# A change to a kernel

A Trainium2 kernel in raw Bass. Each change is traced through the code before it is run; then its result is given, and at the end why.

## The inputs

From the reference program:

~~~python
kernel_name = 'mk_adaln_ffn_d1_seqx_r4_e3c43f'
~~~

The reference program's inputs, by name, type and shape:

~~~text
x: float32 [16, 256, 512]
cond_2048: float32 [16, 512]
L0_cond_W_emb: float32 [512, 1024]
L0_cond_b_emb: float32 [1024]
L0_cond_g_norm: float32 [512]
L0_cond_W_qkv: float32 [512, 1536]
L0_cond_g_q: float32 [32]
L0_cond_g_k: float32 [32]
L0_cond_W_out: float32 [512, 512]
L0_ffn_w_fc: float32 [2048, 512]
L0_ffn_w_proj: float32 [512, 2048]
~~~

## The kernel

This version passes the check below. Parts that the changes do not touch are left out, as marked.

~~~python
from contextlib import ExitStack
import concourse.bass as bass
from concourse import mybir
F32 = mybir.dt.float32
F16 = mybir.dt.float16
BF16 = mybir.dt.bfloat16
ACT = mybir.ActivationFunctionType
ALU = mybir.AluOpType
AX = mybir.AxisListType.X
P = 128
B, N, D = 16, 256, 512
HEADS = 16
DH = D // HEADS
F = 4 * D
TT = N // P
KT = D // P
FT = F // P
HPG = P // DH
GROUPS = HEADS // HPG
QKV_W = 3 * D
EPS = 1e-6
# ... lines 22 to 27 left out
LO_Q, HI_Q, HI_K, LO_K = range(4)
V_SCALE = 16.0
WO_SCALE = 16.0
# ... lines 31 to 34 left out
Y_SCALE = V_SCALE * WO_SCALE
PIECES = [(0, 0), (0, 1), (1, 0), (1, 1)]
MSX_UNIT, MAX_TURN_UNIT = 2, 4
# ... lines 38 to 40 left out
QKV = [[("qkv", n, k) for k in range(KT)] for n in range(4)]
V = [[("v", t, k) for k in range(KT)] for t in range(TT)]
PROJ0, PROJ1 = [[("proj", t, e) for e in range(UNITS)] for t in range(TT)]
FILLER = [QKV[1][0:2], QKV[1][2:4], PROJ1[0:2], PROJ1[2:4],
          PROJ1[4:5], QKV[2][0:2], QKV[2][2:4], PROJ1[5:6],
          QKV[3][0:2], QKV[3][2:4], PROJ1[6:7], PROJ1[7:8],
          V[0][0:3], PROJ0[0:2], V[0][3:4], []]
# ... lines 48 to 55 stand in the diff
HSQ_UNIT = {2: 0, 4: 1, 6: 2}
HSQ_AT = {2: (3,), 4: (4,), 5: (5,), 8: (6,), 9: (7,)}
SUMS_BEFORE = {0: [("h", n) for n in range(1, UNITS)], 7: [("q", n) for n in range(1, 5)],
# ... lines 59 to 71 stand in the diff
def nth(b, per, k):
    return b * per + k
def tile_no(t):
    return TT - t
def live(b):
    return b is not None and not (isinstance(b, int) and b < 0)
def stages(i):
    if not isinstance(i, int):
        return i - 2, i - 1, i, i + 1, i + 2
    return tuple(b if 0 <= b < B else None for b in range(i - 2, i + 3))
def first(b):
    return isinstance(b, int) and b == 0
def filler(i, h):
# ... lines 85 to 96 stand in the diff
    if isinstance(i, int):
        return sum(len(turn_uses(j)) for j in range(-2, i))
    return (i - 1) * FULL + turn_base(1)
def turn(i, use):
    return turn_base(i) + turn_uses(i if isinstance(i, int) else 1).index(use)
def adaln_ffn_kernel(nc, x, xT, condT, w_emb, b_emb, g_norm, g_qk, w_qkv, w_out, w_fcT, w_projT, out):
    with ExitStack() as ctx:
# ... lines 104 to 111 left out
        wo_hi = sb("wo_hi", [P, KT, D], F16)
        wo_lo = sb("wo_lo", [P, KT, D], F16)
        fc_t = sb("fc_t", [P, KT, F], F16)
        proj_t = sb("proj_t", [P, FT, D], F16)
# ... lines 116 to 118 left out
        half = sb("half", [P, HEADS])
# ... lines 120 to 136 left out
        colsum = sb("colsum", [P, D])
        xT_sb = sb("xT_sb", [P, KT, N])
        xtok = sb("xtok", [P, TT, D])
        xres = sb("xres", [P, TT, D])
        junk = sb("junk", [P, D], BF16)
        ssx = sb("ssx", [P, TT])
        msx = sb("msx", [P, TT])
        rx = sb("rx", [P, TT])
# ... lines 145 to 149 left out
        qkn = sb("qkn", [P, 2, D])
# ... lines 151 to 167 left out
        xn1 = sb("xn1", [P, TT, D])
# ... lines 169 to 181 left out
        res = sb("res", [P, D])
        u = xT_sb
        emb_raw = stk[:, :, :, :].rearrange("p h a n -> p (h a n)").bitcast(F32)
        fc_raw = fc_t[:, :, :].rearrange("p k n -> p (k n)").bitcast(F32)
        hs_raw = hs[:, :, :, :].rearrange("p a u n -> p (a u n)").bitcast(F32)
        proj_raw = proj_t[:, :, :].rearrange("p k n -> p (k n)").bitcast(F32)
# ... lines 188 to 194 stand in the diff
        T = bank("T")
        FB = [bank("F0"), bank("F1")]
        YT = [T, FB[1]]
        SB = [bank("SA"), bank("SB")]
# ... lines 199 to 207 left out
        ld_xtok = sem("ld_xtok")
# ... lines 209 to 222 left out
        wq_l = sem("wq_l")
        wo_i = sem("wo_i")
        wo_h = sem("wo_h")
        s_abs = sem("s_abs")
        s_tot = sem("s_tot")
        s_gam = sem("s_gam")
        s_thr = sem("s_thr")
        s_round = sem("s_round")
        s_cut = sem("s_cut")
# ... lines 232 to 242 left out
        ssx_r = sem("ssx_r")
# ... lines 244 to 264 left out
        msx_r = sem("msx_r")
# ... lines 266 to 280 left out
        rx_r = sem("rx_r")
# ... lines 282 to 285 left out
        x_t = x.rearrange("b (t p) f -> b p t f", p=P)
        out_t = out.rearrange("b (t p) f -> b p t f", p=P)
        def run(engine, iteration, qkv_weights, first_weights, last_weights):
            iteration(-2)
            qkv_weights()
            iteration(-1)
            first_weights()
            iteration(0)
            last_weights()
            iteration(1)
            iteration(2)
            with engine.Fori(3, B - 2) as i:
                iteration(i)
            iteration(B - 2)
            iteration(B - 1)
            iteration(B)
            iteration(B + 1)
        def piece_bank(b, n):
            return SB[n - 2] if first(b) and n >= 2 else QB[n % 2]
        def nothing():
# ... lines 306 to 309 left out
        def _(sp):
            for dst, src in ((cond_sb[:, :, :], condT.rearrange("(k p) b -> p k b", p=P)),
                             (bemb_sb[:, :], b_emb), (gn_sb[:, :], g_norm), (gqk_sb[:, :], g_qk)):
                sp.dma_start(dst, src).then_inc(ld_const, 16)
            for k in range(KT):
                sp.dma_start(emb_raw[:, k * 2 * D:(k + 1) * 2 * D], w_emb[k * P:(k + 1) * P, :]).then_inc(ld_emb[k], 16)
            def fc_weights(ks):
                for k in ks:
                    sp.dma_start(ffn_raw[0][k], w_fcT[k * P:(k + 1) * P, :]).then_inc(ld_fc[k], 16)
            def proj_weights(ks):
# ... lines 320 to 336 stand in the diff
                    if live(pre - 1):
                        sp.wait_ge(xlo_r, nth(pre - 1, KT, KT))
# ... lines 339 to 347 stand in the diff
                if late is not None:
                    sp.wait_ge(out_r, nth(late, TT, TT))
                    sp.dma_start(out_t[late], xres[:, :, :]).then_inc(st_out, 16)
                if ffn is not None:
                    if live(ffn - 1):
                        sp.wait_ge(st_out, nth(ffn - 1, 16, 16))
                    sp.dma_start(xres[:, :, :], x_t[ffn]).then_inc(ld_xres, 16)
                if qkv is not None:
                    sp.wait_ge(unturned, turn(i, ("piece", 3)) + 1)
                    if att is not None:
                        sp.wait_ge(s_done, nth(att, HEADS, HEADS))
                    else:
                        sp.wait_ge(emb_done, 1)
                    for j in range(HPG):
                        src, dst = slice(DH * j, DH * j + DH), slice(GROUPS * j, GROUPS * j + GROUPS)
                        for w in range(2):
                            sp.dma_start(stk[0:DH, dst, w, :], qkT[src, :, HI_Q + w, :]).then_inc(dma_stk[j], 16)
                        for c, first in ((1, LO_Q), (2, HI_Q)):
                            sp.dma_start(stk[DH * c:DH * c + DH, dst, :, :], qkT[src, :, first:first + 3:2, :]
                                         ).then_inc(dma_stk[j], 16)
            iteration(-2)
            for w in range(3):
# ... lines 370 to 376 stand in the diff
            with sp.Fori(3, B - 2) as i:
                iteration(i)
            for i in range(B - 2, B + 2):
                iteration(i)
            sp.wait_ge(st_out, nth(B - 1, 16, 16))
        @block.gpsimd
        def _(pool):
# ... lines 384 to 389 left out
            pool.memset(half[:, :], -0.5).then_inc(c_pool, 1)
            pool.memset(magic[:, :], MAGIC).then_inc(c_pool, 1)
            pool.memset(sq[:, :, :, DH:DH + 1], EPS * QKV_SCALE ** 2).then_inc(c_pool, 1)
# ... lines 393 to 398 left out
            def iteration(i):
                late, ffn, att, qkv, pre = stages(i)
                if ffn is not None:
                    for t in range(TT):
                        pool.wait_ge(var1_r, nth(ffn, TT, t + 1))
                        pool.tensor_tensor(rs1[:, t:t + 1], var1[:, t:t + 1], half[:, 0:1], ALU.pow
                                           ).then_inc(rs1_r, 1)
                def add_h(n):
# ... lines 407 to 409 left out
                    pool.tensor_tensor(acc[:, 0, :], hg[:, 0, :] if n == 1 else acc[:, 0, :], hg[:, n, :], ALU.add
                                       ).then_inc(sumh_r, 1)
                def add_q(n):
# ... lines 413 to 415 left out
                    pool.tensor_tensor(acc[:, 1, :], hq[:, 0, :] if n == 1 else acc[:, 1, :], hq[:, n, :], ALU.add
                                       ).then_inc(sumq_r, 1)
                if ffn is not None:
                    if live(ffn - 1):
# ... lines 420 to 426 left out
                for h in range(HEADS):
                    if ffn is not None and att is not None:
                        for kind, n in SUMS_BEFORE.get(h, []):
                            if kind == "h":
# ... lines 431 to 444 stand in the diff
            run(pool, iteration, nothing, first_weights, nothing)
        @block.tensor
        def _(pe):
# ... lines 448 to 450 left out
            for k in range(KT):
                pe.wait_ge(ld_emb[k], 16)
                for n in range(2):
                    mm = pe.matmul(FB[n][0:B, :], cond_sb[:, k, :], w_emb_sb[:, k, n * D:(n + 1) * D],
# ... lines 455 to 461 left out
            def weight_sums(w):
                pe.wait_ge(s_abs, 4 * (w + 1))
                pe.matmul(FB[w][:, 0:4], ones[:, :], parts[:, w, :], start=True, stop=True).then_inc(s_tot, 1)
# ... lines 465 to 470 left out
            def split_mm(dst, x_hi, x_lo, w_hi, w_lo, first, last):
                pe.matmul(dst, x_hi, w_hi, start=first, stop=False)
                pe.matmul(dst, x_hi, w_lo, start=False, stop=False)
                return pe.matmul(dst, x_lo, w_hi, start=False, stop=last)
            def qkv_mm(dst, t, n, k):
                return split_mm(dst, xn_hi[:, k, t * P:(t + 1) * P], xn_lo[:, k, t * P:(t + 1) * P],
                                wq_hi[:, k, n * D:(n + 1) * D], wq_lo[:, k, n * D:(n + 1) * D],
                                k == 0, k == KT - 1)
            def iteration(i):
                late, ffn, att, qkv, pre = stages(i)
                def open_turn(use):
                    before = turn(i, use)
                    if not (isinstance(before, int) and before == 0):
                        pe.wait_ge(unturned, before)
                def value_proj(t, k):
                    if k == 0 and first(qkv):
                        pe.wait_ge(wq_l, 3)
                    if k == 0:
                        pe.wait_ge(qkn_r, nth(qkv, 4, (1 if first(qkv) else 3) + t))
# ... lines 490 to 515 left out
                def group_max(g):
                    if g == 0:
                        pe.wait_ge(qkhi_r, nth(att, 4, 4))
                        pe.wait_ge(vlo_r, nth(att, TT, TT))
                        if live(att - 1):
                            pe.wait_ge(o_r, nth(att - 1, GROUPS, GROUPS))
                        if ffn is not None and live(ffn - 1):
                            pe.wait_ge(res_r, nth(ffn - 1, TT, 1))
                        elif ffn is not None:
                            pe.wait_ge(s_gam, 3)
# ... lines 526 to 538 left out
                def scores(h):
                    if h < GROUPS:
                        pe.wait_ge(dma_stk[h], nth(att, 16 * ROW_COPIES, 16 * ROW_COPIES))
                    if h == 0:
                        pe.wait_ge(dma_m, nth(att, 16, 16))
                        if isinstance(att, int) and att == 0:
# ... lines 545 to 553 left out
                def values(h):
# ... lines 555 to 558 left out
                    if j == 0 and (g > 0 or live(att - 1)):
# ... lines 560 to 569 left out
                def heads_turn(g):
                    pe.wait_ge(o_r, nth(att, GROUPS, g + 1))
                    open_turn(("heads", g))
# ... lines 573 to 575 left out
                def between(item):
                    kind, n, c = item
                    if kind == "qkv" and qkv is not None:
# ... lines 579 to 581 left out
                        if c == 0:
                            if first(qkv):
                                pe.wait_ge(wq_l, w + 1)
# ... lines 585 to 591 left out
                    if kind == "proj" and ffn is not None:
                        if isinstance(ffn, int) and ffn == 0:
# ... lines 594 to 598 left out
                    if kind == "v" and qkv is not None:
                        value_proj(n, c)
                if ffn is not None:
                    pe.wait_ge(unturned, turn_base(i) - 1)
                    if isinstance(ffn, int) and ffn == 0:
                        pe.wait_ge(wo_h, 2)
                    for t, k in [(0, k) for k in range(KT - 1)] + [(1, 0), (0, KT - 1)] + [(1, k) for k in range(1, KT)]:
# ... lines 606 to 611 left out
                        mm = split_mm(SB[t][:, :], oT_hi[:, k, t * P:(t + 1) * P], oT_lo[:, k, t * P:(t + 1) * P],
                                      wo_hi[:, k, :], wo_lo[:, k, :], k == 0, k == KT - 1)
# ... lines 614 to 634 left out
                for n in range(UNITS):
# ... lines 636 to 650 left out
                        group_max(3)
                    if n == MAX_TURN_UNIT and att is not None:
                        pe.wait_ge(max_r, nth(att, HEADS, HEADS))
                        open_turn(("max", 0))
# ... lines 655 to 667 stand in the diff
                        weight_sums(0)
                    for item in filler(i, h):
# ... lines 670 to 676 stand in the diff
                        for k in range(KT):
                            mm = pe.transpose(T[:, k * P:(k + 1) * P], qkn[:, n % 2, k * P:(k + 1) * P], ident[:, :])
                        mm.then_inc(turned, 1)
                    if kind == "rms" and pre is not None:
                        pe.wait_ge(rx_r, nth(pre, 1, 1))
                        open_turn(("rms", 0))
                        for t in range(TT):
                            mm = pe.matmul(T[:, t * P:(t + 1) * P], rx[:, t:t + 1].to_broadcast([P, P]),
                                           ident[:, :], start=True, stop=True)
                        mm.then_inc(turned, 1)
                    if kind == "heads" and att is not None:
                        heads_turn(n)
                    if kind == "stats" and ffn is not None:
# ... lines 690 to 696 left out
                for item in END:
                    if isinstance(item, tuple):
                        if not first(qkv):
                            between(item)
                    elif att is not None:
                        values(item)
                if att is not None:
                    heads_turn(GROUPS - 1)
# ... lines 705 to 719 stand in the diff
                act.wait_ge(s_thr, 2 * (w + 1))
                act.wait_ge(s_abs, 4 * w + 4)
                act.activation(ffn_raw[w][k], ffn_raw[w][k], ACT.Identity, bias=magic[:, 0:1],
                               scale=inv[:, w:w + 1]).then_inc(s_round, 1)
            def iteration(i):
                late, ffn, att, qkv, pre = stages(i)
                if qkv is not None:
                    act.wait_ge(cur_s_r, nth(qkv, 1, 1))
                    if live(qkv - 1):
                        act.wait_ge(vproj_done, nth(qkv - 1, TT, TT))
                    act.wait_ge(unturned, turn(i - 1, ("rms", 0)) + 1)
# ... lines 731 to 736 stand in the diff
                        act.activation(xn1[:, t, :], SB[t][:, :], ACT.Identity, bias=nb1[:, t:t + 1],
                                       scale=rs1[:, t:t + 1]).then_inc(xn1_r, 1)
                if ffn is not None:
                    for t in range(TT):
                        act.wait_ge(turned, turn(i, ("y", t)) + 1)
                        if live(ffn - 1) and t == 0:
# ... lines 743 to 745 left out
                if pre is not None:
                    act.wait_ge(ld_xtok, nth(pre, 16, 16))
                    if live(pre - 1):
                        act.wait_ge(msx_r, nth(pre - 1, 1, 1))
                    for t in range(TT):
                        if t or live(pre - 1):
                            act.wait_ge(ssx_r, nth(pre, TT, t) if t else nth(pre - 1, TT, TT))
                        act.activation(junk[:, :], xtok[:, t, :], ACT.Square, accum_out=ssx[:, t:t + 1]
                                       ).then_inc(ssx_r, 1)
                if ffn is not None:
                    act.preload_act_table(ACT.Gelu)
# ... lines 757 to 766 stand in the diff
                            act.wait_ge(hlo_r, nth(ffn - 1, UNITS, UNITS))
                            act.wait_ge(sumh_r, nth(ffn - 1, UNITS - 1, UNITS - 1))
                        act.activation(hg[:, n, :], FB[(n + 1) % 2][:, :], ACT.Gelu, scale=g_fc16[:, 0:1]
                                       ).then_inc(gelu_r, 1)
                        act.wait_ge(gelu_r, nth(ffn, UNITS, n + 1))
                        if live(ffn - 1) and n == 0:
                            act.wait_ge(proj_done, nth(ffn - 1, TT, TT))
                        act.activation(hs[:, 0, n, :], hg[:, n, :], ACT.Identity, scale=g_inv[:, 0:1]
                                       ).then_inc(hhi_r, 1)
                        if att is None:
                            square_hidden(ffn, n)
# ... lines 778 to 787 stand in the diff
                        act.activation(src, src, ACT.Exp, scale=LOGIT_SCALE).then_inc(p32_r, 1)
                        if h > BEHIND:
                            act.wait_ge(pv_done, nth(att, HEADS, h - BEHIND))
                        elif live(att - 1):
                            act.wait_ge(pv_done, nth(att - 1, HEADS, HEADS))
                        act.wait_ge(p32_r, nth(att, HEADS, h + 1))
                        act.activation(p_hi[:, h % (BEHIND + 1), :, :].rearrange("p k n -> p (k n)"), src, ACT.Copy
                                       ).then_inc(phi_r, 1)
# ... lines 796 to 802 stand in the diff
                    if qkv is not None and h in square_at(qkv):
                        n = square_at(qkv)[h]
                        act.wait_ge(qk_done, nth(qkv, 4, n + 1))
                        if n >= 2 or live(qkv - 1):
                            act.wait_ge(ssq_r, nth(qkv, 4, n - 1) if n >= 2 else nth(qkv - 1, 4, 3 + n))
                        act.activation(sq[:, n % 2, :, 0:DH],
                                       piece_bank(qkv, n)[:, :].rearrange("p (h d) -> p h d", h=HEADS),
# ... lines 810 to 816 stand in the diff
                        if n == 0 and live(qkv - 1):
                            for j in range(HPG):
                                act.wait_ge(dma_stk[j], nth(qkv - 1, 16 * ROW_COPIES, 16 * ROW_COPIES))
                        act.activation(qkT[:, :, (HI_Q, HI_K)[w], t * P:(t + 1) * P], T[:, :].rearrange("p (k n) -> p k n", k=KT),
                                       ACT.Identity, scale=g_k[:, 0:1] if w else 1.0).then_inc(qkhi_r, 1)
                    if kind == "heads" and att is not None:
# ... lines 823 to 829 left out
            def square_hidden(b, n):
                if live(b - 1) and n == 0:
                    act.wait_ge(sumq_r, nth(b - 1, UNITS - 1, UNITS - 1))
                act.activation(hq[:, n, :], hg[:, n, :], ACT.Square).then_inc(hsq_r, 1)
            def value_hi(b, t):
                act.wait_ge(vproj_done, nth(b, TT, t + 1))
                if live(b - 1):
                    act.wait_ge(pv_done, nth(b - 1, HEADS, HEADS))
                act.activation(v_hi[:, t, :, 0:DH], QB[t][:, :].rearrange("p (h d) -> p h d", h=HEADS),
                               ACT.Copy, scale=V_SCALE / QKV_SCALE).then_inc(vhi_r, 1)
            def heads_hi(i, att, g):
                act.wait_ge(turned, turn(i, ("heads", g)) + 1)
                if live(att - 1) and g == 0:
# ... lines 843 to 858 stand in the diff
                dve.tensor_scalar(mod_a[:, k, :], PV[:, k * B:(k + 1) * B], bemb_sb[:, k:k + 1],
                                  gn_sb[:, k:k + 1], ALU.add, ALU.mult).then_inc(s_mod, 1)
                dve.tensor_scalar(mod_s[:, k, :], PV[:, (KT + k) * B:(KT + k + 1) * B],
                                  bemb_sb[:, KT + k:KT + k + 1], None, ALU.add).then_inc(s_mod, 1)
            dve.wait_ge(s_mod, 2 * KT)
            def wq_low(w):
                dve.wait_ge(wq_h, w + 1)
# ... lines 866 to 872 stand in the diff
                dve.tensor_scalar(dst, ffn_raw[w][k], MAGIC, 1.0, ALU.subtract, ALU.min).then_inc(s_cut, 1)
                dve.wait_ge(s_cut, 4 * w + k + 1)
                dve.tensor_scalar(dst, dst, -1.0, None, ALU.max).then_inc(s_tern, 1)
            def magnitude(w):
                dve.wait_ge(s_tot, w + 1)
                dve.tensor_reduce(gam[:, w:w + 1], FB[w][:, 0:4], AX, ALU.add).then_inc(s_gam, 1)
                dve.wait_ge(s_gam, 2 * w + 1)
                dve.tensor_scalar(gam[:, w:w + 1], gam[:, w:w + 1], 1.0 / (D * F), None, ALU.mult
                                  ).then_inc(s_gam, 1)
                dve.wait_ge(s_gam, 2 * w + 2)
                dve.tensor_scalar(den[:, w:w + 1], gam[:, w:w + 1], EPS, None, ALU.add).then_inc(s_thr, 1)
# ... lines 884 to 886 left out
            def out_weights(step):
                if step == "add":
                    dve.wait_ge(ld_wo, 16)
                    for k in range(KT):
                        blk = wo_raw[:, k * D + k * P:k * D + (k + 1) * P]
                        dve.tensor_tensor(blk, blk, ident[:, :], ALU.add).then_inc(wo_i, 1)
                if step == "lo":
                    dve.wait_ge(wo_h, 1)
                    dve.scalar_tensor_tensor(wo_lo[:, :, :].rearrange("p k n -> p (k n)"), wo_raw, WO_SCALE,
                                             wo_hi[:, :, :].rearrange("p k n -> p (k n)"), ALU.mult, ALU.subtract
                                             ).then_inc(wo_h, 1)
            def proj_magnitude():
                magnitude(1)
                dve.tensor_scalar(g_fc16[:, :], gam[:, 0:1], 1.0 / XN_SCALE, None, ALU.mult).then_inc(s_gam, 1)
                dve.reciprocal(g_inv[:, :], gam[:, 0:1]).then_inc(s_gam, 1)
                dve.scalar_tensor_tensor(g_both[:, :], gam[:, 0:1], -1.0, gam[:, 1:2], ALU.mult, ALU.mult
                                         ).then_inc(s_gam, 1)
            def last_weights():
                dve.wait_ge(s_gam, 7)
            def input_lo(b, k):
# ... lines 907 to 909 left out
                dve.scalar_tensor_tensor(xn_lo[:, k, :], u[:, k, :], cur_s[:, k:k + 1], xn_hi[:, k, :],
                                         ALU.add, ALU.subtract).then_inc(xlo_r, 1)
            def value_lo(b, t):
                dve.wait_ge(vhi_r, nth(b, TT, t + 1))
                dve.scalar_tensor_tensor(v_lo[:, t, :, :], QB[t][:, :].rearrange("p (h d) -> p h d", h=HEADS),
                                         V_SCALE / QKV_SCALE, v_hi[:, t, :, 0:DH], ALU.mult, ALU.subtract).then_inc(vlo_r, 1)
# ... lines 916 to 923 left out
            def norm_stats(b, t):
# ... lines 925 to 930 left out
                dve.tensor_scalar(var1[:, t:t + 1], mv[:, t, 1:2], 1.0 / XN_SCALE ** 2,
                                  EPS * (Y_SCALE / XN_SCALE) ** 2, ALU.mult, ALU.add).then_inc(var1_r, 1)
            def norm_bias(b, t):
                dve.wait_ge(rs1_r, nth(b, TT, t + 1))
                dve.scalar_tensor_tensor(nb1[:, t:t + 1], mv[:, t, 0:1], -1.0, rs1[:, t:t + 1],
                                         ALU.mult, ALU.mult).then_inc(nb1_r, 1)
# ... lines 937 to 941 left out
            def heads_out(att, g):
                dve.wait_ge(pv_done, nth(att, HEADS, HPG * (g + 1)))
                pv = PV[:, 0:TT * HPG * VW].rearrange("p (t j w) -> p t j w", t=TT, j=HPG)
                if g or live(att - 1):
# ... lines 946 to 948 left out
                dve.tensor_tensor(o_sb[:, g % 2, :, :].rearrange("p t (j d) -> p t j d", j=HPG), pv[:, :, :, 0:DH],
                                  rden[:, :, :].unsqueeze(3).to_broadcast([P, TT, HPG, DH]), ALU.mult
# ... lines 951 to 954 left out
            def result(b, t):
# ... lines 956 to 958 left out
                if t == 0 or live(b - 1):
                    dve.wait_ge(out_r, nth(b, TT, 1) if t == 0 else nth(b - 1, TT, TT))
                dve.scalar_tensor_tensor(res[:, :], colsum[:, :], c1[:, t:t + 1], FB[t][:, :],
                                         ALU.mult, ALU.subtract).then_inc(res_r, 1)
            def residual(b, t):
# ... lines 964 to 966 left out
                dve.scalar_tensor_tensor(xres[:, t, :], res[:, :], c2[:, t:t + 1], xres[:, t, :],
                                         ALU.mult, ALU.add).then_inc(out_r, 1)
            def iteration(i):
                late, ffn, att, qkv, pre = stages(i)
                if qkv is not None:
                    if live(qkv - 1):
                        dve.wait_ge(xlo_r, nth(qkv - 1, KT, KT))
                    dve.tensor_scalar(cur_s[:, :], mod_s[:, :, bass.ds(qkv, 1)].rearrange("p k o -> p (k o)"),
                                      XQ_SCALE, None, ALU.mult).then_inc(cur_s_r, 1)
                if pre is not None:
                    if live(pre - 1):
                        dve.wait_ge(unturned, turn(i - 1, ("rms", 0)) + 1)
                    dve.tensor_scalar(cur_a[:, :], mod_a[:, :, bass.ds(pre, 1)].rearrange("p k o -> p (k o)"),
                                      XQ_SCALE, None, ALU.mult).then_inc(cur_a_r, 1)
# ... lines 981 to 986 left out
                    norm_stats(ffn, 0)
                maxes((2,))
                if ffn is not None:
# ... lines 990 to 995 stand in the diff
                if ffn is not None:
                    y_lo(i, ffn, 0)
                maxes((6,))
                if ffn is not None:
                    y_lo(i, ffn, 1)
                maxes((7,))
# ... lines 1002 to 1010 stand in the diff
                            input_lo(qkv, k)
                    if n == MAX_TURN_UNIT and att is not None:
                        dve.wait_ge(turned, turn(i, ("max", 0)) + 1)
                        if live(att - 1):
                            dve.wait_ge(dma_m, nth(att - 1, 16, 16))
                        dve.tensor_scalar(mrow[0:HEADS, :], T[0:HEADS, 0:N], -1.0, None, ALU.mult
                                          ).then_inc(unturned, 1)
                    if ffn is not None:
# ... lines 1019 to 1027 stand in the diff
                    if att is not None and h % HPG == BEHIND - 1 and h > HPG:
                        heads_out(att, h // HPG - 1)
                    if att is not None:
                        dve.wait_ge(phi_r, nth(att, HEADS, h + 1))
                        if h > BEHIND or live(att - 1):
                            dve.wait_ge(pv_done, nth(att, HEADS, h - BEHIND) if h > BEHIND else
                                        nth(att - 1, HEADS, HEADS))
# ... lines 1035 to 1055 stand in the diff
                        n = square_at(qkv)[h]
                        dve.wait_ge(qsq_r, nth(qkv, 4, n + 1))
                        if n >= 2 or live(qkv - 1):
                            dve.wait_ge(rqk_r, nth(qkv, 4, n - 1) if n >= 2 else nth(qkv - 1, 4, 3 + n))
                        dve.tensor_reduce(ssq[:, n % 2, :], sq[:, n % 2, :, :], AX, ALU.add).then_inc(ssq_r, 1)
                    if qkv is not None and h in norm_at(qkv):
                        n = norm_at(qkv)[h]
                        dve.wait_ge(rqk_r, nth(qkv, 4, n + 1))
                        dve.tensor_tensor(qkn[:, n % 2, :].rearrange("p (h d) -> p h d", h=HEADS),
# ... lines 1065 to 1071 stand in the diff
                        src = T[:, :].rearrange("p (k n) -> p k n", k=KT)
                        hi, lo = (qkT[:, :, s, t * P:(t + 1) * P] for s in ((HI_Q, LO_Q), (HI_K, LO_K))[w])
                        if w:
                            dve.scalar_tensor_tensor(lo, src, g_k[:, 0:1], hi, ALU.mult, ALU.subtract
                                                     ).then_inc(unturned, 1)
                        else:
                            dve.tensor_tensor(lo, src, hi, ALU.subtract).then_inc(unturned, 1)
                    if kind == "rms" and pre is not None:
                        dve.wait_ge(turned, turn(i, ("rms", 0)) + 1)
                        dve.wait_ge(cur_a_r, nth(pre, 1, 1))
                        dve.wait_ge(ld_xT, nth(pre, 16, 16))
                        for k in range(KT):
                            dve.scalar_tensor_tensor(u[:, k, :], xT_sb[:, k, :], cur_a[:, k:k + 1], T[:, 0:N],
                                                     ALU.mult, ALU.mult).then_inc(u_r if k < KT - 1 else unturned, 1)
                    if kind == "stats" and ffn is not None:
                        dve.wait_ge(turned, turn(i, ("stats", 0)) + 1)
                        if live(ffn - 1):
                            dve.wait_ge(c_r, nth(ffn - 1, 2, 2))
                        dve.tensor_scalar(st[:, :, :].rearrange("p s t -> p (s t)"), T[:, 0:2 * TT], 1.0 / F, None,
                                          ALU.mult).then_inc(unturned, 1)
                        dve.wait_ge(unturned, turn(i, ("stats", 0)) + 1)
                        dve.tensor_tensor(st2[:, :], st[:, 0, :], st[:, 0, :], ALU.mult).then_inc(st2_r, 1)
                        dve.wait_ge(st2_r, nth(ffn, 1, 1))
                        dve.scalar_tensor_tensor(var2[:, :], st[:, 1, :], EPS, st2[:, :], ALU.add, ALU.subtract
                                                 ).then_inc(var2_r, 1)
                    if h == FOLD_AT and ffn is not None:
                        dve.wait_ge(sumh_r, nth(ffn, UNITS - 1, UNITS - 1))
                        dve.wait_ge(sumq_r, nth(ffn, UNITS - 1, UNITS - 1))
                        dve.tensor_tensor(accf[:, :, :], acc[:, :, 0:N], acc[:, :, N:2 * N], ALU.add
                                          ).then_inc(fold_r, 1)
                    if h == STAT_AT and ffn is not None:
                        dve.wait_ge(rs2_r, nth(ffn, 1, 1))
                        dve.tensor_scalar(c1[:, :], st[:, 0, :], g_inv[:, 0:1], None, ALU.mult).then_inc(c_r, 1)
                        dve.tensor_scalar(c2[:, :], rs2[:, :], g_both[:, 0:1], None, ALU.mult).then_inc(c_r, 1)
# ... lines 1106 to 1117 left out
            run(dve, iteration, nothing, nothing, last_weights)
def kernel(x, cond_2048, L0_cond_W_emb, L0_cond_b_emb, L0_cond_g_norm, L0_cond_W_qkv, L0_cond_g_q, L0_cond_g_k,
# ... lines 1120 to 1141 left out
    args = [nc.dram_tensor(k, a.shape, mybir.dt.from_np(a.dtype), kind="ExternalInput").ap()
            for k, a in arrays.items()]
    out = nc.dram_tensor("out", (B, N, D), F32, kind="ExternalOutput").ap()
# ... lines 1145 to 1147 left out
~~~

## The check

Each version is built for the chip and then run in the instruction-level simulator with its race detector on. The run must end, and the outputs must be finite and agree with the reference within bounds. A version can fail by a data race, a semaphore race, a deadlock, NaN or inf, wrong values, a read of memory that it has not written, or a refusal by the build. The simulator fills memory that was never written with NaN and refuses most reads of bytes that still belong to an earlier tile.

## Change 1, to the kernel above

~~~diff
--- before.py
+++ after.py
@@ -48,8 +48,9 @@
 END = V[1][0:1] + [HEADS - 2] + V[1][1:2] + [HEADS - 1] + V[1][2:4]
 SQUARE_AT = {0: 0, 2: 1, 7: 2, 10: 3}
 NORM_AT = {3: 0, 5: 1, 9: 2, 12: 3}
-FIRST_FILLER = {0: QKV[1], 1: QKV[2], 2: QKV[3], 5: V[0][0:2], 6: V[0][2:4], 9: V[1][0:2], 10: V[1][2:4]}
-FIRST_SQUARE_AT, FIRST_NORM_AT = {0: 0, 1: 1, 4: 2, 6: 3}, {3: 0, 5: 1, 7: 2, 9: 3}
+FIRST_FILLER = {1: QKV[1], 2: QKV[2], 3: QKV[3], 5: V[0][0:2], 7: V[0][2:4], 9: V[1][0:2], 11: V[1][2:4]}
+FIRST_SQUARE_AT, FIRST_NORM_AT = {0: 0, 1: 1, 3: 2, 5: 3}, {2: 0, 4: 1, 6: 2, 9: 3}
+FIRST_TURN_AT, FIRST_RMS_AT = {0: ("rms", 0), 4: ("piece", 0), 6: ("piece", 1), 8: ("piece", 2), 10: ("piece", 3)}, 0
 TURN_AT = {4: ("piece", 0), 6: ("heads", 0), 7: ("piece", 1), 8: ("rms", 0), 10: ("heads", 1),
            11: ("piece", 2), 12: ("stats", 0), 13: ("piece", 3), 14: ("heads", 2)}
 FOLD_AT, RMS_AT, RS2_AT, STAT_AT, OUT1_AT = 11, 3, 12, 14, 15
@@ -59,13 +60,14 @@
                10: [("q", n) for n in range(5, 8)]}
 SUMS_AFTER_LOW = 3
 MAGIC = 1.5 * 2.0 ** 23
-WO_AT = {9: "add", 10: "hi", 14: "lo"}
-FC_ABS_AT, FC_SUM_AT = {0: 1, 2: 2, 5: 3}, 12
-FC_ROUND_UNIT = {0: 0, 1: 1, 2: 2, 3: 3}
-PROJ_ABS_UNIT, PROJ_ABS_AT, PROJ_SUM_AT = {4: 0, 5: 1}, {1: 2, 3: 3}, 5
-PROJ_ROUND_AT = {7: 0, 9: 1, 11: 2, 13: 3}
-FC_AT, PROJ_AT = {1: 0, 2: 1, 5: 2, 6: 3}, {8: 0, 10: 1, 12: 2, 14: 3}
-WQ_LOW_UNIT = 2
+WO_LOW_UNIT = 5
+FC_ABS_AT, FC_SUM_AT = {0: 1, 1: 2, 3: 3}, 7
+PROJ_ABS_AT, PROJ_ABS_ORDER = {7: 0, 9: 1}, (0, 1, 3, 2)
+PROJ_SUM_UNIT = 5
+PROJ_ROUND_AT = {2: 0, 4: 1, 6: 2, 9: 3}
+FC_FIRST_UNIT = 6
+FC_AT, PROJ_AT = {1: 1, 3: 2, 5: 3}, {6: 0, 8: 1, 11: 2, 13: 3}
+WQ_LOW_UNIT = {0: 0, 2: 1, 3: 2}
 COLSUM_AT = 1
 def place(h):
     return h % HPG * GROUPS + h // HPG
@@ -85,12 +87,16 @@
     return FIRST_FILLER.get(h, []) if isinstance(i, int) and i < 0 else FILLER[h]
 def square_at(b):
     return FIRST_SQUARE_AT if first(b) else SQUARE_AT
+def turn_at(i):
+    return FIRST_TURN_AT if isinstance(i, int) and i == -1 else TURN_AT
+def rms_at(i):
+    return FIRST_RMS_AT if isinstance(i, int) and i == -1 else RMS_AT
 def norm_at(b):
     return FIRST_NORM_AT if first(b) else NORM_AT
 def turn_uses(i):
     _, ffn, att, qkv, pre = stages(i)
     runs = {"y": ffn, "stats": ffn, "max": att, "heads": att, "piece": qkv, "rms": pre}
-    uses = [("y", 0), ("y", 1), ("max", 0)] + [TURN_AT[slot] for slot in sorted(TURN_AT)] + [("heads", 3)]
+    uses = [("y", 0), ("y", 1), ("max", 0)] + [turn_at(i)[slot] for slot in sorted(turn_at(i))] + [("heads", 3)]
     return [use for use in uses if runs[use[0]] is not None]
 FULL = len(turn_uses(1))
 def turn_base(i):
@@ -188,7 +194,7 @@
         hg_raw = hg[:, :, :].rearrange("p u n -> p (u n)")
         hq_raw = hq[:, :, :].rearrange("p u n -> p (u n)")
         wq_raw = [fc_raw[:, 0:F], fc_raw[:, F:2 * F], hs_raw[:, 0:F]]
-        wo_raw = hg_raw[:, F:2 * F]
+        wo_raw = fc_raw[:, 0:F]
         ffn_raw = [[proj_raw[:, 0:F], proj_raw[:, F:2 * F], hs_raw[:, F:2 * F], hg_raw[:, 0:F]],
                    [hq_raw[:, 0:F], hq_raw[:, F:2 * F], hs_raw[:, 0:F], hg_raw[:, F:2 * F]]]
         QB = [bank("QA"), bank("QB")]
@@ -320,17 +326,17 @@
                 for k in ks:
                     if k == 2:
                         sp.wait_ge(wq_l, 3)
-                    if k == 3:
-                        sp.wait_ge(wo_h, 2)
                     sp.dma_start(ffn_raw[1][k].rearrange("p (k n) -> p k n", k=KT),
                                  w_projT[k * KT * P:(k + 1) * KT * P, :].rearrange("(k p) n -> p k n", p=P)
                                  ).then_inc(ld_proj[k], 16)
+            def input_tokens(b):
+                if live(b - 1):
+                    sp.wait_ge(ssx_r, nth(b - 1, TT, TT))
+                sp.dma_start(xtok[:, :, :], x_t[b]).then_inc(ld_xtok, 16)
             def iteration(i):
                 late, ffn, att, qkv, pre = stages(i)
-                if pre is not None:
-                    if live(pre - 1):
-                        sp.wait_ge(ssx_r, nth(pre - 1, TT, TT))
-                    sp.dma_start(xtok[:, :, :], x_t[pre]).then_inc(ld_xtok, 16)
+                if pre is not None and not (isinstance(i, int) and i == 0):
+                    input_tokens(pre)
                 if isinstance(i, int) and i == -1:
                     fc_weights((0, 1))
                 if pre is not None:
@@ -339,9 +345,11 @@
                     sp.dma_start(xT_sb[:, :, :], xT[pre]).then_inc(ld_xT, 16)
                 if isinstance(i, int) and i == -1:
                     fc_weights((2, 3))
+                    sp.wait_ge(wq_l, 1)
                     sp.dma_start(wo_raw.rearrange("p (k n) -> p k n", k=KT),
                                  w_out.rearrange("(k p) n -> p k n", p=P)).then_inc(ld_wo, 16)
-                    proj_weights((0, 1, 2))
+                    proj_weights(PROJ_ABS_ORDER)
+                    input_tokens(pre + 1)
                 if att is not None:
                     sp.wait_ge(unturned, turn(i, ("max", 0)) + 1)
                     sp.dma_start(stk[MROW:MROW + 1, :, 0, :], mrow[0:HEADS, :]).then_inc(dma_m, 16)
@@ -370,7 +378,6 @@
                 sp.dma_start(wq_raw[w].rearrange("p (k n) -> p k n", k=KT),
                              w_qkv[:, w * D:(w + 1) * D].rearrange("(k p) n -> p k n", p=P)).then_inc(ld_wq[w], 16)
             iteration(-1)
-            proj_weights((3,))
             iteration(0)
             iteration(1)
             iteration(2)
@@ -431,14 +438,14 @@
                                 add_h(n)
                             else:
                                 add_q(n)
+                    if h == rms_at(i) and pre is not None:
+                        pool.wait_ge(msx_r, nth(pre, 1, 1))
+                        pool.tensor_tensor(rx[:, :], msx[:, :], half[:, 0:TT], ALU.pow).then_inc(rx_r, 1)
                     if qkv is not None and h in square_at(qkv):
                         n = square_at(qkv)[h]
                         pool.wait_ge(ssq_r, nth(qkv, 4, n + 1))
                         pool.tensor_tensor(rqk[:, n % 2, :], ssq[:, n % 2, :], half[:, :], ALU.pow
                                            ).then_inc(rqk_r, 1)
-                    if h == RMS_AT and pre is not None:
-                        pool.wait_ge(msx_r, nth(pre, 1, 1))
-                        pool.tensor_tensor(rx[:, :], msx[:, :], half[:, 0:TT], ALU.pow).then_inc(rx_r, 1)
                     if h == RS2_AT and ffn is not None:
                         pool.wait_ge(var2_r, nth(ffn, 1, 1))
                         pool.tensor_tensor(rs2[:, :], var2[:, :], half[:, 0:TT], ALU.pow).then_inc(rs2_r, 1)
@@ -655,13 +662,13 @@
                         for t in range(TT):
                             mm = pe.transpose(T[0:HEADS, t * P:(t + 1) * P], rowmax[:, t, :], ident[:, :])
                         mm.then_inc(turned, 1)
+                        if isinstance(i, int) and i == 0:
+                            weight_sums(1)
                 for item in QKV[0]:
                     between(item)
                 for h in range(HEADS):
                     if att is not None:
                         scores(h)
-                    if isinstance(i, int) and i == 0 and h == PROJ_SUM_AT:
-                        weight_sums(1)
                     if isinstance(i, int) and i == 1 and h == COLSUM_AT:
                         column_sums()
                     if isinstance(i, int) and i == -1 and h == FC_SUM_AT:
@@ -670,7 +677,7 @@
                         between(item)
                     if att is not None and h >= BEHIND:
                         values(h - BEHIND)
-                    kind, n = TURN_AT.get(h, (None, 0))
+                    kind, n = turn_at(i).get(h, (None, 0))
                     if kind == "piece" and qkv is not None:
                         pe.wait_ge(qkn_r, nth(qkv, 4, n + 1))
                         open_turn(("piece", n))
@@ -705,15 +712,16 @@
             run(pe, iteration, nothing, nothing, nothing)
         @block.scalar
         def _(act):
-            def qkv_weights():
-                for w in range(3):
+            def qkv_weights(ws):
+                for w in ws:
                     act.wait_ge(ld_wq[w], 16)
                     act.activation(wq_hi[:, :, w * D:(w + 1) * D], wq_raw[w].rearrange("p (k n) -> p k n", k=KT),
                                    ACT.Identity, scale=WQ_SCALE).then_inc(wq_h, 1)
             def magnitudes(w, k):
+                done = 4 * w + (PROJ_ABS_ORDER.index(k) if w else k)
                 act.wait_ge((ld_fc, ld_proj)[w][k], 16)
-                if w or k:
-                    act.wait_ge(s_abs, 4 * w + k)
+                if done:
+                    act.wait_ge(s_abs, done)
                 act.activation(acc[:, :, :].rearrange("p s n -> p (s n)").bitcast(BF16), ffn_raw[w][k], ACT.Abs,
                                accum_out=parts[:, w, k:k + 1]).then_inc(s_abs, 1)
             def rounded(w, k):
@@ -731,6 +739,16 @@
                     for k in range(KT):
                         act.activation(xn_hi[:, k, :], u[:, k, :], ACT.Identity, bias=cur_s[:, k:k + 1]
                                        ).then_inc(xhi_r, 1)
+                if isinstance(i, int) and i == -1:
+                    qkv_weights((2,))
+                if isinstance(i, int) and i == 0:
+                    magnitudes(1, PROJ_ABS_ORDER[2])
+                    magnitudes(1, PROJ_ABS_ORDER[3])
+                    for k in range(4):
+                        rounded(0, k)
+                    act.wait_ge(wo_i, KT)
+                    act.activation(wo_hi[:, :, :].rearrange("p k n -> p (k n)"), wo_raw, ACT.Identity,
+                                   scale=WO_SCALE).then_inc(wo_h, 1)
                 if ffn is not None:
                     for t in range(TT):
                         act.wait_ge(nb1_r, nth(ffn, TT, t + 1))
@@ -757,10 +775,6 @@
                 if isinstance(i, int) and i == -1:
                     magnitudes(0, 0)
                 for n in range(UNITS):
-                    if isinstance(i, int) and i == 0 and n in FC_ROUND_UNIT:
-                        rounded(0, FC_ROUND_UNIT[n])
-                    if isinstance(i, int) and i == 0 and n in PROJ_ABS_UNIT:
-                        magnitudes(1, PROJ_ABS_UNIT[n])
                     if ffn is not None:
                         act.wait_ge(fc_done, nth(ffn, UNITS, n + 1))
                         if live(ffn - 1) and n == 0:
@@ -778,10 +792,6 @@
                         elif n in HSQ_UNIT:
                             square_hidden(ffn, HSQ_UNIT[n])
                 for h in range(HEADS):
-                    if isinstance(i, int) and i == -1 and WO_AT.get(h) == "hi":
-                        act.wait_ge(wo_i, KT)
-                        act.activation(wo_hi[:, :, :].rearrange("p k n -> p (k n)"), wo_raw, ACT.Identity,
-                                       scale=WO_SCALE).then_inc(wo_h, 1)
                     if att is not None:
                         act.wait_ge(s_done, nth(att, HEADS, h + 1))
                         src = SB[h % 2][:, :]
@@ -796,7 +806,7 @@
                         if ffn is not None:
                             for n in HSQ_AT.get(h, ()):
                                 square_hidden(ffn, n)
-                    if isinstance(i, int) and i == 0 and h in PROJ_ABS_AT:
+                    if isinstance(i, int) and i == -1 and h in PROJ_ABS_AT:
                         magnitudes(1, PROJ_ABS_AT[h])
                     if isinstance(i, int) and i == 0 and h in PROJ_ROUND_AT:
                         rounded(1, PROJ_ROUND_AT[h])
@@ -810,7 +820,7 @@
                                        ACT.Square, scale=DH ** -0.5).then_inc(qsq_r, 1)
                     if isinstance(i, int) and i == -1 and h in FC_ABS_AT:
                         magnitudes(0, FC_ABS_AT[h])
-                    kind, n = TURN_AT.get(h, (None, 0))
+                    kind, n = turn_at(i).get(h, (None, 0))
                     if kind == "piece" and qkv is not None:
                         t, w = PIECES[n]
                         act.wait_ge(turned, turn(i, ("piece", n)) + 1)
@@ -843,16 +853,20 @@
                     act.wait_ge(y_done, nth(att - 1, TT, TT))
                 act.activation(oT_hi[:, g, :], T[:, 0:N], ACT.Copy).then_inc(ohi_r, 1)
             act.wait_ge(s_gk, 1)
-            run(act, iteration, qkv_weights, nothing, lambda: act.wait_ge(s_gam, 7))
+            run(act, iteration, lambda: qkv_weights((0, 1)), nothing, lambda: act.wait_ge(s_gam, 7))
         @block.vector
         def _(dve):
             dve.wait_ge(ld_const, 64)
             dve.wait_ge(c_pool, C_POOL)
             dve.tensor_tensor(g_k[:, :], gqk_sb[:, 0:1], gqk_sb[:, 1:2], ALU.mult).then_inc(s_gk, 1)
             dve.tensor_scalar(bemb_sb[:, 0:KT], bemb_sb[:, 0:KT], 1.0, None, ALU.add).then_inc(s_bemb, 1)
+            def mean_square(b):
+                dve.wait_ge(ssx_r, nth(b, TT, TT))
+                dve.tensor_scalar(msx[:, :], ssx[:, :], 1.0 / D, EPS, ALU.mult, ALU.add).then_inc(msx_r, 1)
             dve.wait_ge(emb_done, 1)
             for n in range(2):
                 dve.tensor_copy(xn1[0:B, n, :], FB[n][0:B, :]).then_inc(emb_copied, 1)
+            mean_square(0)
             dve.wait_ge(s_bemb, 1)
             dve.wait_ge(emb_turned, 1)
             for k in range(KT):
@@ -866,7 +880,6 @@
                 dve.scalar_tensor_tensor(wq_lo[:, :, w * D:(w + 1) * D], wq_raw[w].rearrange("p (k n) -> p k n", k=KT),
                                          WQ_SCALE, wq_hi[:, :, w * D:(w + 1) * D], ALU.mult, ALU.subtract
                                          ).then_inc(wq_l, 1)
-            wq_low(0)
             def ternary(w, k):
                 dst = fc_t[:, k, :] if w == 0 else proj_t[:, 4 * k:4 * k + 4, :].rearrange("p k n -> p (k n)")
                 dve.wait_ge(s_round, 4 * w + k + 1)
@@ -990,6 +1003,8 @@
                     norm_bias(ffn, 0)
                     norm_stats(ffn, 1)
                 maxes((3,))
+                if isinstance(i, int) and i == 0:
+                    out_weights("add")
                 if ffn is not None:
                     norm_bias(ffn, 1)
                 maxes((4, 5))
@@ -1002,9 +1017,15 @@
                 if late is not None:
                     result(late, 0)
                 for n in range(UNITS):
-                    if isinstance(i, int) and i == -1 and n == WQ_LOW_UNIT:
-                        wq_low(1)
-                        wq_low(2)
+                    if isinstance(i, int) and i == -1 and n in WQ_LOW_UNIT:
+                        wq_low(WQ_LOW_UNIT[n])
+                    if isinstance(i, int) and i == 0 and n == PROJ_SUM_UNIT:
+                        proj_magnitude()
+                    if isinstance(i, int) and i == 0 and n == WO_LOW_UNIT:
+                        out_weights("lo")
+                    if isinstance(i, int) and i == 0 and n == FC_FIRST_UNIT:
+                        dve.wait_ge(wo_h, 2)
+                        ternary(0, 0)
                     maxes(MAX_BEFORE_LOW[n])
                     if n == INPUT_LOW_UNIT and qkv is not None:
                         for k in range(KT):
@@ -1019,9 +1040,8 @@
                         dve.wait_ge(hhi_r, nth(ffn, UNITS, n + 1))
                         dve.scalar_tensor_tensor(hs[:, 1, n, :], hg[:, n, :], g_inv[:, 0:1], hs[:, 0, n, :],
                                                  ALU.mult, ALU.subtract).then_inc(hlo_r, 1)
-                    if n == MSX_UNIT and pre is not None:
-                        dve.wait_ge(ssx_r, nth(pre, TT, TT))
-                        dve.tensor_scalar(msx[:, :], ssx[:, :], 1.0 / D, EPS, ALU.mult, ALU.add).then_inc(msx_r, 1)
+                    if n == MSX_UNIT and pre is not None and not first(pre):
+                        mean_square(pre)
                 if late is not None:
                     residual(late, 0)
                 for h in range(HEADS):
@@ -1035,21 +1055,17 @@
                         dve.tensor_tensor(p_lo[:, h % (BEHIND + 1), :, :],
                                           SB[h % 2][:, :].rearrange("p (k n) -> p k n", k=TT),
                                           p_hi[:, h % (BEHIND + 1), :, :], ALU.subtract).then_inc(plo_r, 1)
-                    if isinstance(i, int) and i == -1 and h in WO_AT:
-                        out_weights(WO_AT[h])
                     if isinstance(i, int) and i == -1 and h == FC_SUM_AT:
                         magnitude(0)
                     if isinstance(i, int) and i == 0 and h in FC_AT:
                         ternary(0, FC_AT[h])
-                    if isinstance(i, int) and i == 0 and h == PROJ_SUM_AT:
-                        proj_magnitude()
                     if isinstance(i, int) and i == 0 and h in PROJ_AT:
                         ternary(1, PROJ_AT[h])
                     if isinstance(i, int) and i == 1 and h == COLSUM_AT:
                         dve.wait_ge(s_cs, 1)
                         dve.tensor_copy(colsum[:, :], FB[0][:, :]).then_inc(s_cs, 1)
                         dve.wait_ge(s_cs, 2)
-                    kind, n = TURN_AT.get(h, (None, 0))
+                    kind, n = turn_at(i).get(h, (None, 0))
                     if kind == "heads" and att is not None:
                         heads_lo(att, n)
                     if qkv is not None and h in square_at(qkv):
@@ -1065,7 +1081,7 @@
                                           piece_bank(qkv, n)[:, :].rearrange("p (h d) -> p h d", h=HEADS),
                                           rqk[:, n % 2, :].unsqueeze(2).to_broadcast([P, HEADS, DH]), ALU.mult
                                           ).then_inc(qkn_r, 1)
-                    kind, n = TURN_AT.get(h, (None, 0))
+                    kind, n = turn_at(i).get(h, (None, 0))
                     if kind == "piece" and qkv is not None:
                         t, w = PIECES[n]
                         dve.wait_ge(qkhi_r, nth(qkv, 4, n + 1))
~~~

### Trace

1. Hunks in order.
 - Schedule constants: FIRST_* tables, new FIRST_TURN_AT/FIRST_RMS_AT, weight-preparation slots.
 - Helpers `turn_at`, `rms_at`; `turn_uses` now takes `turn_at(i)`.
 - `wo_raw` moves from `hg_raw[:, F:2*F]` to `fc_raw[:, 0:F]`.
 - SP: no `wo_h` wait before proj block 3, `wait_ge(wq_l, 1)` before the wo load, proj order (0,1,3,2), xtok of batch 2 loaded in iteration -1.
 - Pool: the rx pow precedes the rqk pow.
 - PE: `weight_sums(1)` moves to unit 4 of iteration 0, into FB[1].
 - ACT: `qkv_weights` split, `done` count, magnitudes, rounding and wo_hi at the top of iteration 0.
 - DVE: `mean_square(0)` in the prelude; wq_low, wo, proj_magnitude and ternary moved.

2. Turn numbering. `stages(-1)` gives late, ffn and att None, qkv 0, pre 1. Uses at -1 become rms, piece 0 to 3: five, as before, so later bases do not shift. The base at -1 is 1 (the rms turn of -2). The rms opens on unturned >= 1, and piece 3 finishes at 6, which is SP's `turn(i, ("piece", 3)) + 1`. PE, ACT and DVE all take `turn_at(i)`, and a loop variable gets TURN_AT. Consistent.

3. Can the rms at h = 0 of iteration -1 deadlock? PE needs rx_r 2, from Pool at h = 0 after msx_r 2. DVE issues `mean_square(1)` at unit 2, after wq_low(0) at unit 0 and wq_low(1) at unit 2, which need wq_h 1 and 2. ACT supplies both between iterations -2 and -1. ssx_r 4 comes from ACT's squares in iteration -1, after `qkv_weights((2,))`. In Pool at h = 0 the rx pow now comes first, so it does not sit behind ssq_r. DVE's rms then needs ld_xT 32; SP issues that after xlo_r 4, from input_lo in the DVE units, before h = 0. No cycle.

4. Does the prelude `mean_square(0)` hang? It waits ssx_r 2, from ACT iteration -2, which needs only s_gk (issued earlier by DVE) and ld_xtok 16. SP loads that after constants and emb, with no wait on DVE printed. The embedding copies are issued before it, so PE's emb transposes do not depend on it. Iteration -2 skips the second call by `not first(pre)`, so msx_r counts 1, 2, 3 by batch.

5. First pieces. QKV[0] runs before the heads, then QKV[1], [2], [3] at h 1, 2, 3; squares at 0, 1, 3, 5; norms at 2, 4, 6, 9; turns at 4, 6, 8, 10. Each consumer's slot is at or after its producer's. Could rqk slot 0 be overwritten before norm 0 reads it? Pool's pow 2 waits ssq_r 3, which DVE issues at h = 3 after norm 0 at h = 2; the Trainium skill gives VectorE a strict FIFO. Pow 3 follows the h = 5 reduce, after norm 1 at 4. qkn slot 0 is rewritten at DVE h = 6, after DVE's own piece 0 turn at h = 4, which waited on ACT and so on PE's transpose. Slot 1 is rewritten at 9 after the turn at 6. V[0] reuses QA under qkn_r 1 and V[1] reuses QB under qkn_r 2.

6. New wo location. `fc_raw[:, 0:F]` is also wq_raw[0], and covers fc_t blocks 0 and 1. Who may still read w_qkv block 0? ACT's high part and wq_low(0); wq_low(0) waits wq_h 1, and SP waits wq_l 1 before the load, so both are finished. Who overwrites wo early? `ternary(0, 0)` at unit 6 of iteration 0 stands behind `dve.wait_ge(wo_h, 2)`: ACT's hi is 1, DVE's lo is 2. ternary(0,1) comes later at h = 1. The hi read waits `wo_i` KT = 4, after DVE's adds, which wait ld_wo 16.

7. Proj loads. Block 3 lies in hg_raw[F:2F], where wo no longer lives, so its dropped `wo_h` wait has nothing to protect. Block 2 lies on wq_raw[2] and keeps `wq_l` 3, reached at unit 3 of iteration -1. Block 2 is loaded last, and no ACT instruction before that wait needs it.

8. s_abs. fc blocks give 1 to 4: (0,0) before the units, then h 0, 1, 3. Proj order 0,1,3,2 has `done` 4, 5, 6, 7, ending at 8. PE's h = 7 sum waits 4; the unit 4 sum waits 8. All increments are ACT's, so each threshold has one meaning. Each Abs overwrites acc after the previous completed.

9. Iteration 0 cycle test. ACT: xn_hi, magnitudes of 3 and 2, rounded(0, 0..3) on s_thr 2 (magnitude(0), DVE h = 7 of -1), then wo_i 4. DVE gives wo_i after maxes 3; its PE group maxima depend on qkhi and vlo from iteration -1 in the printed waits. PE reaches unit 4, waits max_r 16, then s_abs 8, already on ACT's path ahead of wo_i. DVE unit 5 waits s_tot 2, then wo_h 1; unit 6 waits wo_h 2 and s_round 1. Every wait points backwards.

10. FB[1]: could weight_sums(1) overwrite scores that maxes still read? It follows `max_r` nth(0, 16, 16), so every maximum is done. At iteration 1 group_max waits s_gam 3, the reduce that empties FB[1]. The bank addresses in group_max are left out, but those waits cover either FB bank. FB[0]'s sum at h = 7 of -1 is earlier than before.

11. Rounding of proj at ACT h 2, 4, 6, 9 needs s_thr 4, from DVE unit 5. Ternary proj at DVE h 6, 8, 11, 13 needs s_round 5 to 8. Writing proj_t over fc's raw blocks 0 and 1 begins at h = 6, after ternary(0,3) at h = 5; s_cut keeps the order 1 to 8. ACT at iteration 1 rewrites hg only after nb1_r, which DVE issues after all of iteration 0.

12. xtok: batch 2 overwrites it after ssx_r 4, when both reads of batch 1 are done; iteration 0 skips its load, and ACT waits 48, the third load. Iteration 1 waits ssx_r 6 for batch 3.

13. Removed names (WO_AT, PROJ_SUM_AT, FC_ROUND_UNIT, PROJ_ABS_UNIT) have no printed use left. No new operand or buffer appears beyond slices already legal for the same engines. The riskiest new access is the wo load over wq_raw[0], closed by `sp.wait_ge(wq_l, 1)` and, at the other end, `dve.wait_ge(wo_h, 2)`. Residual risk sits in unprinted waits; the forecast is a pass.

Verdict before the run: it passes the check (chance of passing: 86 in 100).

### Result

The version passed the check. It also gave the right result on a Trainium2 chip.

## Why change 1 passed

A near version failed with a data race:

~~~text
RaceCondition: Single-core race (core 0)
WRITE(fc_t) without proper synchronization with prior op READ(fc_t) which is DVE instruction #86, but this WRITE is only synchronized with DVE instructions through #82.
Prior Instruction I-6476 : DVE TensorScalarPtr wait:S[wo_h]>=1 out=[dt.float16@wo_lo_set:[[2048, 128], [1, 2048]]] in=[dt.float32@fc_t_set:[[4096, 128], [1, 2048]], 16, dt.float16@wo_hi_set:[[2048, 128], [1, 2048]]] op0=AluOpType.mult reverse0=False op1=AluOpType.subtract reverse1=False apply_transpose=False is_tensor_scalar_addr=False is_scalar_tensor_tensor=True is_tensor_tensor_scan=False negate_second_output=False  update:S[wo_h]++1
[cut]
~~~

From that version to this one:

~~~diff
--- before.py
+++ after.py
@@ -1025,4 +1025,5 @@
                         out_weights("lo")
                     if isinstance(i, int) and i == 0 and n == FC_FIRST_UNIT:
+                        dve.wait_ge(wo_h, 2)
                         ternary(0, 0)
                     maxes(MAX_BEFORE_LOW[n])
~~~

The weakest place is the new home of the w_out staging, `wo_raw = fc_raw[:, 0:F]`. It covers `fc_t` blocks 0 and 1, the first two outputs of `ternary(0, k)`.

In iteration 0 DVE issues `out_weights("lo")` at unit 5, which reads all of `wo_raw`. At unit 6 it issues `ternary(0, 0)`, which writes `fc_t[:, 0, :]`. The line between them is `dve.wait_ge(wo_h, 2)`. ACT's high part raises `wo_h` to 1 and DVE's low part to 2, so the wait covers both readers, and also the later block 1.

The near version lacks only that line. Its message names the prior READ of `fc_t`, DVE instruction #86: wait `wo_h>=1`, output `wo_lo`, update `wo_h`, which is `out_weights("lo")`. The WRITE was synchronized with DVE only through #82. The message does not print the writer; `ternary(0, 0)` is likely.

The deciding rule follows from the message together with the repair, since the message does not print the writer: a DVE write after a DVE read of the same bytes needs a wait or an explicit drain even on one engine. The Trainium skill's VectorE page measures only same-engine read-after-write, so it supports the caution without stating this case. The near version on a chip: not run.

At the other end, `sp.wait_ge(wq_l, 1)` holds the w_out load until `wq_low(0)` has read `wq_raw[0]`.

The trace in hindsight. The forecast was right. Step 6 decided it: `wo_raw` covers `fc_t` blocks 0 and 1, and `ternary(0, 0)` "stands behind" `dve.wait_ge(wo_h, 2)`, reached as 1 from ACT and 2 from DVE. Step 13 named the same line.

Step 4 is false in "needs only s_gk": ACT's second square in iteration -2 also waits `ssx_r` 1, raised by its own first square, so its conclusion stands.

Steps 9 and 10 rest partly on left-out lines (the `MAX_BEFORE_LOW` table, the banks in `group_max`); step 13 admits "unprinted waits". The pass settles the doubt about a hang or race there for the simulator, and the chip run gave the right result.

To carry over. When a staging buffer is moved onto bytes that a later instruction of the same VectorE queue overwrites, check for an explicit drain or a wait that covers the last reader before the first overwriting instruction, as `wo_h` 2 does here.
